# A change to a kernel

A Trainium2 kernel in raw Bass. Each change is traced through the code before it is run; then its result is given, and at the end why.

## The inputs

From the reference program:

~~~python
kernel_name = 'mk_gnn_preln_d2_gnn_r64_2385e5'
~~~

The reference program's inputs, by name, type and shape:

~~~text
x: float32 [50000, 96]
src: int32 [12500]
dst: int32 [12500]
edge_attr_96: float32 [12500, 96]
L0_gnn_W_self: float32 [96, 96]
L0_gnn_W_neigh: float32 [96, 96]
L0_gnn_b: float32 [96]
L1_gnn_W_edge: float32 [96, 96]
L1_gnn_b_edge: float32 [96]
L1_gnn_eps: float32 []
L1_gnn_W1: float32 [96, 96]
L1_gnn_b1: float32 [96]
L1_gnn_W2: float32 [96, 96]
L1_gnn_b2: float32 [96]
~~~

## The kernel

This version passes the check below. Parts that the changes do not touch are left out, as marked.

~~~python
from collections import Counter
from contextlib import ExitStack, contextmanager
import numpy as np
import concourse.bass as bass
from concourse import mybir
N_NODES = 50000
N_EDGES = 12500
H = 96
LN_EPS = 1e-5
P = 128
RING = 4
ACT_TILES = ((), (), (0, 1), (2, 3), (4, 5), (6, 7))
OWN_TILES = (8, 9)
HALF = 5
UNIT = 2 * HALF
COLS = HALF * P
K1 = H + 1
PAIRS = -(-N_NODES // (UNIT * P))
ROWS = N_NODES // (P * UNIT) * UNIT
SLOTS = -(-N_EDGES // (UNIT * P)) * UNIT * P
ETILES = SLOTS // P
EUNITS = ETILES // UNIT
CHUNKS = 2 * EUNITS
FULL_ROWS = N_EDGES // P
REST = N_EDGES - FULL_ROWS * P
MAP_ROWS = 80
BIG = 1 << 17
f32, bf16, i32 = mybir.dt.float32, mybir.dt.bfloat16, mybir.dt.int32
ALU = mybir.AluOpType
ACT = mybir.ActivationFunctionType
class Tally:
    def __init__(self):
        self.base, self.now, self.per, self.i = Counter(), Counter(), {}, None
    def at(self, name, k=1):
        fixed = self.base[name] + self.now[name] + k
        if self.i is None or not self.per.get(name):
            return fixed
        return self.i * self.per[name] + fixed
    def take(self, name, n=1):
        value = self.at(name)
        self.now[name] += n
        return value
    @contextmanager
    def loop(self, engine, times, per):
        self.base.update(self.now)
        self.now.clear()
        with engine.Fori(0, times) as i:
            self.i, self.per = i, per
            yield i
            for name, n in self.now.items():
                assert n == per.get(name, 0), (name, n, per.get(name))
        self.i, self.per = None, {}
        self.now.clear()
        for name, n in per.items():
            self.base[name] += n * times
LN_TICKS = 12
RSQRT_MAGIC = float(0x5F1FFFF9 - (1 << 22) - (1 << 30))
RSQRT_K, RSQRT_C = 0.703952253, 0.703952253 * 2.38924456
NODES_TWICE = {"F0": 6, "F1": 10, "F2": 4, "N0": 4, "N1": 4, "z1": 2, "z2": 2}
def build(nc, x, src, dst, edge_attr, w_self, w_neigh, b_self, w_edge, b_edge, eps, w1, b1, w2, b2, out):
    slot_of_node = nc.dram_tensor("slot_of_node", (N_NODES, 1), i32, kind="Internal").ap()
    x_slots = nc.dram_tensor("x_slots", (2 * EUNITS, P, UNIT * H), f32, kind="Internal").ap()
    table = [nc.dram_tensor(f"neigh_table{l}", (SLOTS, H), f32, kind="Internal").ap() for l in range(3)]
    edge_rows = nc.dram_tensor("edge_rows", (SLOTS, H), f32, kind="Internal").ap()
    with ExitStack() as ctx:
        def sb(name, shape, dt=f32):
            return ctx.enter_context(nc.sbuf_tensor(name, shape, dt))
        def sem(name):
            return ctx.enter_context(nc.semaphore(name))
        ident = sb("ident", [P, P])
        w_raw = sb("w_raw", [H, 5, H])
        WS = sb("WS", [K1, K1])
        WN = sb("WN", [K1, K1])
        WE = sb("WE", [K1, H])
        W1 = sb("W1", [K1, H])
        W1S = sb("W1S", [K1, H])
        W2 = sb("W2", [K1, H])
        eps1 = sb("eps1", [P, 1])
# ... lines 79 to 82 left out
        end_idx = sb("end_idx", [P, ETILES, 2], i32)
# ... lines 84 to 86 left out
        ering = sb("ering", [P, 2, UNIT, 2], i32)
        qring = sb("qring", [P, 2, UNIT], i32)
        R = sb("R", [P, RING, UNIT, H])
        z1 = sb("z1", [P, UNIT, K1])
        z2 = sb("z2", [P, UNIT, K1])
        ha = sb("ha", [K1, COLS])
        hb = sb("hb", [K1, COLS])
        ga = sb("ga", [K1, COLS])
        gb = sb("gb", [K1, COLS])
        state = sb("state", [K1, 2 * SLOTS])
        same = sb("same", [K1, SLOTS], bf16)
        xg = sb("xg", [P, 2, UNIT, H])
        G = sb("G", [P, 2, HALF, H])
        T = sb("T", [P, 2, HALF, H])
        S = sb("S", [K1, 2, COLS])
        rdeg = sb("rdeg", [P, ETILES])
        er = sb("er", [P, HALF, H])
        st = sb("st", [P, 2 * UNIT, 6])
        mean = sb("mean", [P, 2 * UNIT])
        diff = sb("diff", [P, 2 * UNIT])
        var = sb("var", [P, 2 * UNIT])
        rstd = sb("rstd", [P, 2 * UNIT])
        shift = sb("shift", [P, UNIT])
        F = {f"F{k}": ctx.enter_context(nc.psum_tensor(f"F{k}", [P, 1024], f32)) for k in range(3)}
        Nb = {f"N{k}": ctx.enter_context(nc.psum_tensor(f"N{k}", [P, 512], f32)) for k in range(2)}
        full = {k: sem(f"{k}_full") for k in (*F, *Nb)}
        done = {k: sem(f"{k}_done") for k in (*F, *Nb)}
        z_full = {k: sem(f"{k}_full") for k in ("z1", "z2", "z3")}
        z2_act = sem("z2_act")
        shift_ready = sem("shift_ready")
        ln_tick = sem("ln_tick")
# ... lines 118 to 122 left out
        idx_copied = sem("idx_copied")
        map_in = [sem(f"map_in{u}") for u in range(2)]
        q_in = [sem(f"q_in{u}") for u in range(2)]
        q_copied = sem("q_copied")
        pool_order = sem("pool_order")
        g_zero = [sem(f"g_zero{u}") for u in range(2)]
        g_in = [sem(f"g_in{u}") for u in range(2)]
        scanned = sem("scanned")
        deg_done = sem("deg_done")
# ... lines 132 to 147 left out
        edges_copied = sem("edges_copied")
        e_in = [sem(f"e_in{u}") for u in range(2)]
        state_copied = sem("state_copied")
        x1_tick = sem("x1_tick")
        h_mixed = sem("h_mixed")
        yo = [sem(f"yo{u}") for u in range(2)]
        def node_rows(t, pair):
            own = t[0:P * ROWS, :].rearrange("(p r) f -> p r f", p=P)
            return own[:, bass.ds(pair * UNIT, UNIT), :]
        def last_rows(t):
            return t[N_NODES - P * UNIT:N_NODES, :].rearrange("(p r) f -> p r f", p=P)
        def slot_rows(t, chunk):
            return t[bass.ds(chunk * COLS, COLS), :].rearrange("(t p) f -> p t f", p=P)
        block = ctx.enter_context(nc.Block())
        @block.sync
        def _(sp):
# ... lines 164 to 179 left out
            for m, b in ((WS, b_self), (WE, b_edge), (W1, b1), (W1S, b1), (W2, b2)):
                sp.dma_start(m[H:K1, 0:H], b.rearrange("(a f) -> a f", a=1)).then_inc(loaded_b, 16)
            sp.dma_start(eps1[:], eps.rearrange("(a f) -> a f", a=1).broadcast_to([P, 1])).then_inc(loaded_b, 16)
            dst_all = state[:, SLOTS:SLOTS + N_EDGES].bitcast(i32)
            dst_row = dst.rearrange("(a e) -> a e", a=1)
# ... lines 185 to 192 left out
            def nodes(i, k, load=True, sage=True, last=False):
                if load:
                    sp.wait_ge(y_out[k], 16 * (i + 1))
                    rows = last_rows(x) if last else node_rows(x, 4 * i + 4 + k)
                    sp.dma_start(R[:, k], rows).then_inc(x_in[k], 16)
                t.take("N1", int(sage))
                sp.wait_ge(done["N1"], t.take("N1") + 1)
                b = (k + 1) % RING
                if last and not load:
                    for j in range(RING):
                        sp.wait_ge(y_out[j], 16 * (PAIRS // RING - (j == b)))
                rows = last_rows(out) if last and not load else node_rows(out, 4 * i + 1 + k)
                sp.dma_start(rows, R[:, b]).then_inc(y_out[b], 16)
            t.take("N1")
            nodes(-1, 3, load=False)
            TURNS = PAIRS // RING - 1
# ... lines 209 to 217 left out
            with t2.loop(sp, EUNITS, {"u": 1}) as i:
                for u in range(2):
                    sp.wait_ge(xg_in[u], 16 * UNIT * t2.at("u"))
                    sp.dma_start(x_slots[bass.ds(2 * i + u, 1), :, :].rearrange("a p c -> (a p) c"),
                                 xg[:, u].rearrange("p t f -> p (t f)")).then_inc(xg_out[u], 16)
                t2.take("u")
            for l in range(3):
                with t.loop(sp, EUNITS, {"T": 2}) as i:
                    for u in range(2):
                        sp.wait_ge(t_full, t.take("T"))
                        sp.dma_start(slot_rows(table[l], 2 * i + u), T[:, u]).then_inc(t_out[u], 16)
            sp.wait_ge(t_out[0], 16 * 3 * EUNITS)
            sp.wait_ge(t_out[1], 16 * 3 * EUNITS)
            sp.wait_ge(xg_out[0], 16 * EUNITS)
            sp.wait_ge(xg_out[1], 16 * EUNITS)
            sp.wait_ge(edges_copied, 32)
            def last_loads(i, u):
                for k, j in ((0, i), (1, i + EUNITS)):
                    sp.dma_start(xg[:, 0, k * HALF:(k + 1) * HALF, :].rearrange("p t f -> p (t f)"),
                                 x_slots[bass.ds(j, 1), :, u * HALF * H:(u + 1) * HALF * H]
                                 .rearrange("a p c -> (a p) c")).then_inc(e_in[u], 16)
                sp.dma_start(T[:, 0], slot_rows(table[2], 2 * i + u)).then_inc(e_in[u], 16)
                sp.dma_start(er[:], slot_rows(edge_rows, 2 * i + u)).then_inc(e_in[u], 16)
            with t.loop(sp, EUNITS, {"N1": 4}) as i:
                for u in range(2):
                    sp.wait_ge(done["N1"], t.take("N1", 2))
                    last_loads(i, u)
            sp.wait_ge(yo[0], 16 * HALF * EUNITS)
            sp.wait_ge(yo[1], 16 * HALF * EUNITS)
        @block.gpsimd
        def _(pool):
            t = Tally()
            pool.memset(ident[:], 0.0).then_inc(consts_pool, 1)
            pool.memset(G[:], 0.0).then_inc(consts_pool, 1)
            pool.wait_ge(consts_pool, 2)
# ... lines 253 to 256 left out
            pool.wait_ge(consts_pool, 4)
            def order():
                pool.sem_inc(pool_order, 1)
            def copy_indices(to, of):
                pool.tensor_copy(to, of).then_inc(idx_copied, 1)
                pool.wait_ge(idx_copied, t.take("copy"))
                order()
            def map_unit(unit, u, first):
                if not first:
                    pool.wait_ge(map_in[u], 16 * UNIT * t.at("map", 0))
                    order()
                copy_indices(ering[:, u], end_idx[:, bass.ds(unit * UNIT, UNIT), :])
                for k in range(UNIT):
                    pool.indirect_dma_start(
                        out=slot_of_node, out_offset=bass.IndirectOffsetOnAxis(ap=ering[:, u, k, 0:1], axis=0),
                        in_=ering[:, u, k, 1:2], in_offset=None, bounds_check=N_NODES - 1,
                        oob_is_err=False).then_inc(map_in[u], 16)
            def map_lookup(unit, u):
                copy_indices(iring[:, u], x_idx[:, bass.ds(unit * UNIT, UNIT)])
                for k in range(UNIT):
                    pool.indirect_dma_start(
                        out=qring[:, u, k:k + 1], out_offset=None, in_=slot_of_node,
                        in_offset=bass.IndirectOffsetOnAxis(ap=iring[:, u, k:k + 1], axis=0),
                        bounds_check=N_NODES - 1, oob_is_err=False).then_inc(q_in[u], 16)
            def rows_unit(unit, u, first):
                if not first:
                    pool.wait_ge(xg_out[u], 16 * t.at("rows", 0))
                    order()
                    pool.wait_ge(zg_full, t.at("zg") - 2)
                    order()
                t.take("zg")
                copy_indices(iring[:, u], x_idx[:, bass.ds(unit * UNIT, UNIT)])
                for k in range(UNIT):
                    pool.indirect_dma_start(
                        out=xg[:, u, k, :], out_offset=None, in_=x,
                        in_offset=bass.IndirectOffsetOnAxis(ap=iring[:, u, k:k + 1], axis=0),
                        bounds_check=N_NODES - 1, oob_is_err=False).then_inc(xg_in[u], 16)
            pool.wait_ge(idx_ready, 3)
            pool.wait_ge(map_cleared, 16)
# ... lines 296 to 317 left out
                for u in range(2):
                    rows_unit(2 * i + 2 + u, u, False)
                t.take("rows")
            def neighbours(l, i, u):
                pool.wait_ge(g_zero[u], t.at("g"))
                order()
                copy_indices(iring[:, u, 0:HALF], q_idx[:, bass.ds((2 * i + u) * HALF, HALF)])
                for k in range(HALF):
                    pool.indirect_dma_start(
                        out=G[:, u, k, :], out_offset=None, in_=table[l],
                        in_offset=bass.IndirectOffsetOnAxis(ap=iring[:, u, k:k + 1], axis=0),
                        bounds_check=SLOTS - 1, oob_is_err=False).then_inc(g_in[u], 16)
            pool.wait_ge(q_copied, EUNITS)
            for u in range(2):
# ... lines 332 to 340 left out
            for b in range(RING):
                pool.wait_ge(y_out[b], 16 * (PAIRS // RING))
            for u in range(2):
                pool.wait_ge(t_out[u], 16 * EUNITS * 3)
            t.base["N1"] = 2 * PAIRS
            with t.loop(pool, EUNITS, {"copy": 4, "g": 1, "N1": 4}) as i:
                for u in range(2):
                    neighbours(2, i, u)
                    copy_indices(ering[:, u, 0:HALF], end_idx[:, bass.ds((2 * i + u) * HALF, HALF), :])
                    pool.wait_ge(done["N1"], t.take("N1", 2) + 2)
                    order()
                    for k in range(HALF):
                        pool.indirect_dma_start(
                            out=out, out_offset=bass.IndirectOffsetOnAxis(ap=ering[:, u, k, 0:1], axis=0),
                            in_=R[:, 2 + u, k, :], in_offset=None, bounds_check=N_NODES - 1,
                            oob_is_err=False).then_inc(yo[u], 16)
                t.take("g")
        @block.tensor
        def _(pe):
            t = Tally()
            def claim(name):
                pe.wait_ge(done[name], t.at(name))
            def fill(name, last):
                last.then_inc(full[name], 1)
                t.take(name)
            def transposes(name, z):
                for k in range(HALF):
                    last = nc.tensor.transpose(F[name][0:z.shape[2], k * P:(k + 1) * P], z[:, k, :], ident[:])
                fill(name, last)
            def wide(name, w, h, rows, more=()):
                for lo, n in ((0, 512), (512, COLS - 512)):
                    tiles = [k for k in range(HALF) if lo <= k * P < lo + n] if more else []
                    last = nc.tensor.matmul(F[name][0:rows, lo:lo + n], w, h[:, lo:lo + n] if not callable(h)
                                            else h(lo, n), start=True, stop=True)
                    for k in tiles:
                        last = nc.tensor.matmul(F[name][0:H, k * P:(k + 1) * P], more[k], ident[:],
                                                start=False, stop=True, skip_group_check=True)
                fill(name, last)
            def tall(name, h, w, width):
                for k in range(HALF):
                    last = nc.tensor.matmul(Nb[name][:, k * width:(k + 1) * width], h[:, k * P:(k + 1) * P], w,
                                            start=True, stop=True)
                fill(name, last)
            pe.wait_ge(consts_pool, 3)
            pe.wait_ge(loaded_w, 16 * 5)
            claim("F0")
            for n in range(5):
                last = nc.tensor.transpose(F["F0"][0:H, n * H:(n + 1) * H], w_raw[:, n, :],
                                           ident[0:H, 0:H])
            fill("F0", last)
            pe.wait_ge(rows_ready, 1)
            claim("N0")
            for k in range(3):
                last = nc.tensor.transpose(Nb["N0"][:, k * ETILES:(k + 1) * ETILES], rows_f[:, k, :],
                                           ident[0:ETILES, 0:ETILES])
            fill("N0", last)
            pe.wait_ge(weights_sb, 1)
            pe.wait_ge(loaded_b, 16 * 6)
            pe.wait_ge(consts_dve, 3)
            def nodes(first, second):
                if first:
                    pe.wait_ge(z_full["z1"], t.take("z1"))
                    claim("F0")
                    transposes("F0", z1[:, 0:HALF, :])
# ... lines 405 to 414 left out
                if second:
                    pe.wait_ge(z2_act, t.at("z2"))
                    pe.wait_ge(z_full["z2"], t.at("z2"))
                    t.take("z2")
                    claim("F2")
# ... lines 420 to 442 left out
            with t.loop(pe, EUNITS, {"F2": 4, "zg": 2}):
                for u in range(2):
                    pe.wait_ge(zg_full, t.take("zg"))
                    for half in range(2):
                        claim("F2")
                        transposes("F2", z1[:, half * HALF:(half + 1) * HALF, :])
            for l in range(3):
                def columns(side, c):
                    return lambda lo, n: state[:, bass.ds(side * SLOTS + c * COLS + lo, n)]
                pe.wait_ge(done["F2"], t.at("F2", 0) + 1)
                with t.loop(pe, EUNITS, {"F0": 2 * (l > 0), "N0": 2, "F1": 2 * (l < 2), "scan": 2, "T": 2,
                                         "g": int(l > 0)}) as i:
                    for u in range(2):
                        c = 2 * i + u
                        if l:
                            pe.wait_ge(g_in[u], 16 * HALF * t.at("g"))
                            claim("F0")
                            wide("F0", WS[:], columns(0, c), K1, [G[:, u, k, :] for k in range(HALF)])
                        pe.wait_ge(scanned, t.take("scan"))
                        claim("N0")
                        tall("N0", S[:, u], WN[:], K1)
                        if l < 2:
                            pe.wait_ge(t_full, t.take("T"))
                            claim("F1")
                            wide("F1", WS[:], columns(1, c), K1, [T[:, u, k, :] for k in range(HALF)])
                        else:
                            t.take("T")
                    t.take("g", int(l > 0))
            with t.loop(pe, EUNITS, {"F0": 2, "F1": 4, "F2": 4, "N0": 2, "N1": 4, "z3": 2, "hc": 2, "mix": 2,
                                     "e": 1}) as i:
                for u in range(2):
                    pe.wait_ge(state_copied, t.take("hc"))
                    claim("N0")
                    tall("N0", ha, WS[:, 0:H], H)
                    claim("N1")
                    tall("N1", hb, WS[:, 0:H], H)
                    pe.wait_ge(e_in[u], 16 * 4 * t.at("e"))
                    claim("F2")
                    transposes("F2", er[:, :, :])
                    pe.wait_ge(z_full["z3"], t.take("z3"))
                    claim("F0")
                    transposes("F0", z2[:, 0:HALF, :])
                    claim("F1")
                    transposes("F1", z2[:, HALF:UNIT, :])
                    claim("F2")
                    pe.wait_ge(done["F0"], t.at("F0"))
                    for lo, n in ((0, 512), (512, COLS - 512)):
                        nc.tensor.matmul(F["F2"][0:H, lo:lo + n], WE[:], ga[:, lo:lo + n], start=True, stop=False)
                        last = nc.tensor.matmul(F["F2"][0:H, lo:lo + n], ident[0:H, 0:H], ha[0:H, lo:lo + n],
                                                start=False, stop=True)
                    fill("F2", last)
                    pe.wait_ge(h_mixed, t.take("mix"))
                    claim("F1")
                    wide("F1", W1[:], gb, H)
                    claim("F1")
                    claim("N1")
                    tall("N1", gb, W2[:], H)
                t.take("e")
        @block.scalar
        def _(act):
            t = Tally()
            for name in F:
                act.sem_inc(done[name], 1)
            def drain(name, to, rows, relu=True):
                act.wait_ge(full[name], t.take(name))
                nc.scalar.activation(to, F[name][0:rows, 0:COLS], ACT.Relu if relu else ACT.Copy)\
                    .then_inc(done[name], 1)
            act.wait_ge(full["F0"], t.take("F0"))
            act.wait_ge(consts_dve, 3)
            for n, (m, w) in enumerate(((WS, 0), (WN, 1), (WE, 2), (W1, 3), (W2, 4))):
                last = nc.scalar.activation(m[0:H, 0:H], F["F0"][0:H, w * H:(w + 1) * H], ACT.Copy)
            last = nc.scalar.activation(W1S[0:H, :], F["F0"][0:H, 3 * H:4 * H], ACT.Copy)
            last.then_inc(done["F0"], 1)
            def normalise(rows, tiles):
                for k in tiles:
                    last = nc.scalar.activation(z2[:, k, 0:H], rows[:, k, :], ACT.Identity,
                                                bias=shift[:, k:k + 1], scale=rstd[:, k:k + 1])
                return last
            def nodes(b, first, second):
                for n, tiles in enumerate(ACT_TILES):
                    if first:
                        name, to = (("F0", ha), ("F1", hb))[n % 2]
                        drain(name, to[:], K1)
                    if second and tiles:
                        if not any(ACT_TILES[:n]):
                            act.wait_ge(shift_ready, t.take("shift"))
                        last = normalise(R[:, b], tiles)
                        if not any(ACT_TILES[n + 1:]):
                            last.then_inc(z2_act, 1)
                if second:
                    drain("F2", ga[:], K1)
# ... lines 534 to 542 left out
            with t.loop(act, EUNITS, {"F2": 4}) as i:
                for k in range(4):
                    if k == 0:
                        act.wait_ge(same_ready, 1)
                    drain("F2", state[:, bass.ds((4 * i + k) * COLS, COLS)], K1)
            for l in range(3):
                with t.loop(act, EUNITS, {"F0": 2 * (l > 0), "F1": 2 * (l < 2)}) as i:
                    for u in range(2):
# ... lines 551 to 553 left out
                        if l < 2:
                            drain("F1", state[:, bass.ds(SLOTS + c * COLS, COLS)], K1)
            act.wait_ge(done["F0"], t.at("F0", 0) + 1)
            act.wait_ge(done["F1"], t.at("F1", 0) + 1)
            t.base["N1"] = 2 * PAIRS
            with t.loop(act, EUNITS, {"F0": 2, "F1": 4, "F2": 4, "N1": 4}) as i:
                for u in range(2):
                    c = 2 * i + u
                    act.wait_ge(done["N1"], t.take("N1", 2))
                    nc.scalar.activation(ha[:], state[:, bass.ds(c * COLS, COLS)], ACT.Copy)
                    nc.scalar.activation(hb[:], state[:, bass.ds(SLOTS + c * COLS, COLS)], ACT.Copy)\
                        .then_inc(state_copied, 1)
                    drain("F2", ga[0:H, :], H, relu=False)
                    drain("F0", ha[:], K1)
                    drain("F1", hb[:], K1)
                    drain("F2", ga[0:H, :], H)
                    drain("F1", gb[0:H, :], H)
        @block.vector
        def _(dve):
            t = Tally()
# ... lines 574 to 587 left out
            nc.vector.memset(WS[:], 0.0)
            nc.vector.memset(same[:], 0.0).then_inc(consts_dve, 1)
            dve.wait_ge(consts_dve, 2)
            nc.vector.memset(WN[H:K1, H:K1], 1.0)
            nc.vector.memset(WS[H:K1, H:K1], 1.0).then_inc(consts_dve, 1)
            dve.wait_ge(done["F0"], 2)
            dve.wait_ge(loaded_b, 16 * 6)
            nc.vector.tensor_scalar(eps1[:], eps1[:], 1.0, None, ALU.add).then_inc(dve_prep, 1)
            dve.wait_ge(dve_prep, 1)
            nc.vector.tensor_scalar(W1S[0:H, :], W1S[0:H, :], eps1[0:H, :], None, ALU.mult).then_inc(weights_sb, 1)
            dve.wait_ge(loaded_rows, 16 * 6)
            nc.vector.tensor_copy(rows_f[:, 0, :], rows_i[:, 0, :])
            nc.vector.tensor_scalar(rows_f[:, 1, :], rows_i[:, 1, :], float(N_NODES - 1), None, ALU.min)
            nc.vector.tensor_tensor(cont[:], rows_i[:, 1, :], rows_i[:, 2, :], ALU.is_equal).then_inc(dve_prep, 1)
            dve.wait_ge(dve_prep, 2)
            nc.vector.tensor_scalar(cont[:], cont[:], float(BIG), None, ALU.mult).then_inc(dve_prep, 1)
            dve.wait_ge(dve_prep, 3)
            nc.vector.tensor_tensor(rows_f[:, 2, :], cont[:], rows_i[:, 1, :], ALU.add).then_inc(rows_ready, 1)
            dve.wait_ge(full["N0"], t.take("N0"))
            dve.wait_ge(consts_pool, 4)
            idx_t = Nb["N0"]
# ... lines 609 to 612 left out
            dve.sem_inc(done["N0"], 1)
# ... lines 614 to 617 left out
            def tick(last):
                last.then_inc(ln_tick, 1)
                dve.wait_ge(ln_tick, t.take("ln"))
            def statistics(rows, col):
                for k in range(UNIT):
                    last = nc.vector.bn_stats(st[:, col + k, :], rows[:, k, :])
                return last
            def moments(c):
                nc.vector.tensor_tensor(mean[:, c], st[:, c, 1], st[:, c, 4], ALU.add)
                nc.vector.tensor_tensor(diff[:, c], st[:, c, 1], st[:, c, 4], ALU.subtract)
                tick(nc.vector.scalar_tensor_tensor(out=var[:, c], in0=st[:, c, 2], scalar=H * LN_EPS,
                                                    in1=st[:, c, 5], op0=ALU.add, op1=ALU.add))
                nc.vector.tensor_scalar(mean[:, c], mean[:, c], 0.5, None, ALU.mult)
                tick(nc.vector.scalar_tensor_tensor(out=diff[:, c], in0=diff[:, c], scalar=-0.125, in1=diff[:, c],
                                                    op0=ALU.mult, op1=ALU.mult))
                tick(nc.vector.scalar_tensor_tensor(out=var[:, c], in0=var[:, c], scalar=-0.5 / H,
                                                    in1=diff[:, c], op0=ALU.mult, op1=ALU.add))
                tick(nc.vector.tensor_scalar(rstd[:, c].bitcast(i32), var[:, c].bitcast(i32), -0.5, RSQRT_MAGIC,
                                             ALU.mult, ALU.add))
                tick(nc.vector.scalar_tensor_tensor(out=diff[:, c], in0=var[:, c], scalar=3.0 * RSQRT_K,
                                                    in1=rstd[:, c], op0=ALU.mult, op1=ALU.mult))
                tick(nc.vector.tensor_tensor(diff[:, c], diff[:, c], rstd[:, c], ALU.mult))
                tick(nc.vector.scalar_tensor_tensor(out=rstd[:, c], in0=diff[:, c], scalar=1.5 * RSQRT_C,
                                                    in1=rstd[:, c], op0=ALU.add, op1=ALU.mult))
                tick(nc.vector.scalar_tensor_tensor(out=diff[:, c], in0=var[:, c], scalar=1.0 / 2.25,
                                                    in1=rstd[:, c], op0=ALU.mult, op1=ALU.mult))
                tick(nc.vector.tensor_tensor(diff[:, c], diff[:, c], rstd[:, c], ALU.mult))
                tick(nc.vector.scalar_tensor_tensor(out=diff[:, c], in0=diff[:, c], scalar=5.0 / 3.0,
                                                    in1=diff[:, c], op0=ALU.add, op1=ALU.mult))
                tick(nc.vector.scalar_tensor_tensor(out=rstd[:, c], in0=diff[:, c], scalar=1.25,
                                                    in1=rstd[:, c], op0=ALU.add, op1=ALU.mult))
            def normalise(rows, z, col, tiles=range(UNIT)):
                for k in tiles:
                    last = nc.vector.tensor_scalar(z[:, k, 0:H], rows[:, k, :], mean[:, col + k:col + k + 1],
                                                   rstd[:, col + k:col + k + 1], ALU.subtract, ALU.mult)
                return last
            def layernorm(rows, z):
                tick(statistics(rows, UNIT))
                moments(slice(UNIT, 2 * UNIT))
                return normalise(rows, z, UNIT)
            def add_rows(name, to, rows):
                dve.wait_ge(full[name], t.take(name))
                nc.vector.tensor_tensor(to, rows, Nb[name][:, 0:HALF * H].rearrange("p (t f) -> p t f", f=H),
                                        ALU.add).then_inc(done[name], 1)
# ... lines 662 to 722 left out
            def messages(l, c, u, first):
                if l:
                    dve.wait_ge(done["F0"], t.take("F0") + 1)
                scan(c, u, state[:, bass.ds(c * COLS, COLS)])
                if l:
                    nc.vector.memset(G[:, u], 0.0).then_inc(g_zero[u], 1)
                dve.wait_ge(full["N0"], t.take("N0"))
                sums = Nb["N0"][:, 0:HALF * K1].rearrange("p (t f) -> p t f", f=K1)
                if l == 0:
                    nc.vector.reciprocal(rdeg[:, bass.ds(c * HALF, HALF)], sums[:, :, H]).then_inc(deg_done, 1)
                    dve.wait_ge(deg_done, t.take("deg"))
                if not first:
                    dve.wait_ge(t_out[u], 16 * t.at("t_out", 0))
                    dve.wait_ge(full["F1"], t.at("F1", 0) - 1)
                t.take("F1", int(l < 2))
                nc.vector.tensor_tensor(T[:, u], sums[:, :, 0:H],
                                        rdeg[:, bass.ds(c * HALF, HALF)].unsqueeze(2).broadcast_to([P, HALF, H]),
                                        ALU.mult).then_inc(t_full, 1)
                dve.wait_ge(t_full, t.take("T"))
                dve.sem_inc(done["N0"], 1)
            t.take("F0")
            t.take("F0", 3 * PAIRS)
            for l in range(3):
# ... lines 746 to 753 left out
                with t.loop(dve, EUNITS - start, per) as i:
                    for u in range(2):
                        messages(l, 2 * i + 2 * start + u, u, False)
                    t.take("t_out")
            dve.wait_ge(y_out[2], 16 * (PAIRS // RING))
            dve.wait_ge(y_out[3], 16 * (PAIRS // RING))
            def last(c, u, first):
                dve.wait_ge(e_in[u], 16 * 4 * t.at("e"))
                add_rows("N0", xg[:, 0, lo], xg[:, 0, lo])
                add_rows("N1", xg[:, 0, hi], xg[:, 0, hi])
                dve.wait_ge(done["N1"], t.at("N1", 0) + 1)
                dve.wait_ge(g_in[u], 16 * HALF * (2 * EUNITS + t.at("e")))
                nc.vector.tensor_tensor(xg[:, 0, lo], xg[:, 0, lo], G[:, u], ALU.add)
                nc.vector.tensor_tensor(xg[:, 0, hi], xg[:, 0, hi], T[:, 0], ALU.add).then_inc(x1_tick, 1)
                dve.wait_ge(x1_tick, t.take("x1"))
                nc.vector.memset(G[:, u], 0.0).then_inc(g_zero[u], 1)
                layernorm(xg[:, 0], z2).then_inc(z_full["z3"], 1)
                dve.wait_ge(done["F2"], t.take("F2", 2) + 2)
                scan_rows(c, u)
                dve.wait_ge(done["F1"], t.take("F1", 2) + 1)
                dve.wait_ge(scanned, t.at("scan", 0))
                nc.vector.scalar_tensor_tensor(out=gb[0:H, :], in0=hb[0:H, :], scalar=eps1[0:H, :],
                                               in1=S[0:H, u], op0=ALU.mult, op1=ALU.add).then_inc(h_mixed, 1)
                if not first:
                    dve.wait_ge(yo[u], 16 * HALF * t.at("e", 0))
                add_rows("N1", R[:, 2 + u, lo], xg[:, 0, hi])
            def scan_rows(c, u):
                dve.wait_ge(scanned, t.at("scan", 0))
                nc.vector.tensor_tensor_scan(S[0:H, u], same[0:H, bass.ds(c * COLS, COLS)], ga[0:H, :],
                                             S[0:H, 1 - u, COLS - 1:COLS], ALU.mult, ALU.add)\
                    .then_inc(scanned, 1)
                t.take("scan")
            per = {"e": 1, "N0": 2, "N1": 4, "x1": 2, "ln": 2 * LN_TICKS, "F2": 4, "F1": 4, "scan": 2}
            for u in range(2):
                last(u, u, True)
            t.take("e")
            with t.loop(dve, EUNITS - 1, per) as i:
                for u in range(2):
                    last(2 * i + 2 + u, u, False)
                t.take("e")
_INS = ["x", "src", "dst", "edge_attr_96", "L0_gnn_W_self", "L0_gnn_W_neigh", "L0_gnn_b", "L1_gnn_W_edge",
        "L1_gnn_b_edge", "L1_gnn_eps", "L1_gnn_W1", "L1_gnn_b1", "L1_gnn_W2", "L1_gnn_b2"]
def kernel(**inputs):
    import concourse.bacc as bacc
    from concourse.bass_utils import run_bass_kernel_spmd
    nc = bacc.Bacc("TRN2", target_bir_lowering=False, num_devices=1)
    arrays, args = {}, []
    for name in _INS:
        a = np.ascontiguousarray(inputs[name])
        if a.ndim == 0:
            a = a.reshape(1)
        arrays["in_" + name] = a
        args.append(nc.dram_tensor("in_" + name, a.shape, mybir.dt.from_np(a.dtype), kind="ExternalInput").ap())
    out = nc.dram_tensor("out", (N_NODES, H), f32, kind="ExternalOutput").ap()
    (x, src, dst, edge_attr, w_self, w_neigh, b, w_edge, b_edge, eps, w1, b1, w2, b2) = args
    build(nc, x, src, dst, edge_attr, w_self, w_neigh, b, w_edge, b_edge, eps, w1, b1, w2, b2, out)
    return run_bass_kernel_spmd(nc, [arrays], core_ids=[0]).results[0]["out"]
~~~

## The check

Each version is built for the chip and then run in the instruction-level simulator with its race detector on. The run must end, and the outputs must be finite and agree with the reference within bounds. A version can fail by a data race, a semaphore race, a deadlock, NaN or inf, wrong values, a read of memory that it has not written, or a refusal by the build. The simulator fills memory that was never written with NaN and refuses most reads of bytes that still belong to an earlier tile. The race detector takes semaphore waits and drains, with what follows from them, as order. Queue order serves between TensorE's matmuls and transposes, except in the row-tile case below; on another engine it does not order a compute instruction's write after an earlier compute instruction's read, whatever the distance. It also counts as data races, when nothing orders them, two engines on one PSUM bank and 32-partition quadrant, reads included; two matmuls from different row tiles of one tiling mode into one bank and quadrant; and two Pool instructions in which different Q7 cores both read or both write the same 16 partitions, the cores being counted from each operand's start partition. A wait on an engine's compute instruction covers its earlier compute instructions. Most reads of SBUF or PSUM bytes last written under another tensor's name are refused, padding included.

## Change 1, to the kernel above

~~~diff
--- before.py
+++ after.py
@@ -8,6 +8,7 @@
 H = 96
 LN_EPS = 1e-5
 P = 128
+LAST_ACT = range(5)
 RING = 4
 ACT_TILES = ((), (), (0, 1), (2, 3), (4, 5), (6, 7))
 OWN_TILES = (8, 9)
@@ -56,6 +57,8 @@
 LN_TICKS = 12
 RSQRT_MAGIC = float(0x5F1FFFF9 - (1 << 22) - (1 << 30))
 RSQRT_K, RSQRT_C = 0.703952253, 0.703952253 * 2.38924456
+N1_LAST = 2 * PAIRS
+F2_LAST = 2 * PAIRS + 4 * EUNITS
 NODES_TWICE = {"F0": 6, "F1": 10, "F2": 4, "N0": 4, "N1": 4, "z1": 2, "z2": 2}
 def build(nc, x, src, dst, edge_attr, w_self, w_neigh, b_self, w_edge, b_edge, eps, w1, b1, w2, b2, out):
     slot_of_node = nc.dram_tensor("slot_of_node", (N_NODES, 1), i32, kind="Internal").ap()
@@ -100,7 +103,7 @@
         T = sb("T", [P, 2, HALF, H])
         S = sb("S", [K1, 2, COLS])
         rdeg = sb("rdeg", [P, ETILES])
-        er = sb("er", [P, HALF, H])
+        er = sb("er", [P, 2, HALF, H])
         st = sb("st", [P, 2 * UNIT, 6])
         mean = sb("mean", [P, 2 * UNIT])
         diff = sb("diff", [P, 2 * UNIT])
@@ -111,7 +114,7 @@
         Nb = {f"N{k}": ctx.enter_context(nc.psum_tensor(f"N{k}", [P, 512], f32)) for k in range(2)}
         full = {k: sem(f"{k}_full") for k in (*F, *Nb)}
         done = {k: sem(f"{k}_done") for k in (*F, *Nb)}
-        z_full = {k: sem(f"{k}_full") for k in ("z1", "z2", "z3")}
+        z_full = {k: sem(f"{k}_full") for k in ("z1", "z2")}
         z2_act = sem("z2_act")
         shift_ready = sem("shift_ready")
         ln_tick = sem("ln_tick")
@@ -125,6 +128,7 @@
         q_in = [sem(f"q_in{u}") for u in range(2)]
         q_copied = sem("q_copied")
         pool_order = sem("pool_order")
+        act_order = sem("act_order")
         g_zero = [sem(f"g_zero{u}") for u in range(2)]
         g_in = [sem(f"g_in{u}") for u in range(2)]
         scanned = sem("scanned")
@@ -148,7 +152,6 @@
         edges_copied = sem("edges_copied")
         e_in = [sem(f"e_in{u}") for u in range(2)]
         state_copied = sem("state_copied")
-        x1_tick = sem("x1_tick")
         h_mixed = sem("h_mixed")
         yo = [sem(f"yo{u}") for u in range(2)]
         def node_rows(t, pair):
@@ -231,17 +234,24 @@
             sp.wait_ge(xg_out[0], 16 * EUNITS)
             sp.wait_ge(xg_out[1], 16 * EUNITS)
             sp.wait_ge(edges_copied, 32)
-            def last_loads(i, u):
-                for k, j in ((0, i), (1, i + EUNITS)):
-                    sp.dma_start(xg[:, 0, k * HALF:(k + 1) * HALF, :].rearrange("p t f -> p (t f)"),
+            def last_loads(turn, u, n1=None):
+                if n1 is not None:
+                    sp.wait_ge(done["N1"], n1)
+                for k, j in ((0, turn), (1, turn + EUNITS)):
+                    sp.dma_start(xg[:, u, k * HALF:(k + 1) * HALF, :].rearrange("p t f -> p (t f)"),
                                  x_slots[bass.ds(j, 1), :, u * HALF * H:(u + 1) * HALF * H]
                                  .rearrange("a p c -> (a p) c")).then_inc(e_in[u], 16)
-                sp.dma_start(T[:, 0], slot_rows(table[2], 2 * i + u)).then_inc(e_in[u], 16)
-                sp.dma_start(er[:], slot_rows(edge_rows, 2 * i + u)).then_inc(e_in[u], 16)
-            with t.loop(sp, EUNITS, {"N1": 4}) as i:
-                for u in range(2):
-                    sp.wait_ge(done["N1"], t.take("N1", 2))
-                    last_loads(i, u)
+                sp.dma_start(T[:, u], slot_rows(table[2], 2 * turn + u)).then_inc(e_in[u], 16)
+                if n1 is not None:
+                    sp.wait_ge(full["F2"], F2_LAST + 1 + 2 * (2 * turn + u - 2))
+                sp.dma_start(er[:, u], slot_rows(edge_rows, 2 * turn + u)).then_inc(e_in[u], 16)
+            last_loads(0, 0)
+            last_loads(0, 1)
+            last_loads(1, 0, N1_LAST + 2)
+            last_loads(1, 1, N1_LAST + 1 + 2)
+            with t.loop(sp, EUNITS - 2, {}) as i:
+                for u in range(2):
+                    last_loads(i + 2, u, N1_LAST + 1 + 2 * (2 * i + 2 + u))
             sp.wait_ge(yo[0], 16 * HALF * EUNITS)
             sp.wait_ge(yo[1], 16 * HALF * EUNITS)
         @block.gpsimd
@@ -318,8 +328,8 @@
                 for u in range(2):
                     rows_unit(2 * i + 2 + u, u, False)
                 t.take("rows")
-            def neighbours(l, i, u):
-                pool.wait_ge(g_zero[u], t.at("g"))
+            def neighbours(l, i, u, back=0):
+                pool.wait_ge(g_zero[u], t.at("g", 1 + back))
                 order()
                 copy_indices(iring[:, u, 0:HALF], q_idx[:, bass.ds((2 * i + u) * HALF, HALF)])
                 for k in range(HALF):
@@ -342,19 +352,37 @@
                 pool.wait_ge(y_out[b], 16 * (PAIRS // RING))
             for u in range(2):
                 pool.wait_ge(t_out[u], 16 * EUNITS * 3)
-            t.base["N1"] = 2 * PAIRS
-            with t.loop(pool, EUNITS, {"copy": 4, "g": 1, "N1": 4}) as i:
-                for u in range(2):
-                    neighbours(2, i, u)
-                    copy_indices(ering[:, u, 0:HALF], end_idx[:, bass.ds((2 * i + u) * HALF, HALF), :])
-                    pool.wait_ge(done["N1"], t.take("N1", 2) + 2)
+            def scatter(turn, u, first=False, final=False):
+                if not first:
+                    pool.wait_ge(yo[u], 16 * HALF * turn)
                     order()
-                    for k in range(HALF):
-                        pool.indirect_dma_start(
-                            out=out, out_offset=bass.IndirectOffsetOnAxis(ap=ering[:, u, k, 0:1], axis=0),
-                            in_=R[:, 2 + u, k, :], in_offset=None, bounds_check=N_NODES - 1,
-                            oob_is_err=False).then_inc(yo[u], 16)
+                copy_indices(ering[:, u, 0:HALF], end_idx[:, bass.ds((2 * turn + u) * HALF, HALF), :])
+                pool.wait_ge(done["N1"], N1_LAST + 1 + 2 * (2 * turn + u) + (2 if final else 3))
+                order()
+                for k in range(HALF):
+                    pool.indirect_dma_start(
+                        out=out, out_offset=bass.IndirectOffsetOnAxis(ap=ering[:, u, k, 0:1], axis=0),
+                        in_=R[:, 2 + u, k, :], in_offset=None, bounds_check=N_NODES - 1,
+                        oob_is_err=False).then_inc(yo[u], 16)
+            neighbours(2, 0, 0)
+            neighbours(2, 0, 1)
+            t.take("g")
+            neighbours(2, 1, 0)
+            def turn_round(turn, first=False):
                 t.take("g")
+                neighbours(2, turn + 1, 1, -1)
+                scatter(turn, 0, first)
+                neighbours(2, turn + 2, 0)
+                scatter(turn, 1, first)
+            turn_round(0, True)
+            with t.loop(pool, EUNITS - 3, {"copy": 4, "g": 1}) as i:
+                turn_round(i + 1)
+            t.take("g")
+            neighbours(2, EUNITS - 1, 1, -1)
+            scatter(EUNITS - 2, 0)
+            scatter(EUNITS - 2, 1)
+            scatter(EUNITS - 1, 0)
+            scatter(EUNITS - 1, 1, final=True)
         @block.tensor
         def _(pe):
             t = Tally()
@@ -376,10 +404,13 @@
                         last = nc.tensor.matmul(F[name][0:H, k * P:(k + 1) * P], more[k], ident[:],
                                                 start=False, stop=True, skip_group_check=True)
                 fill(name, last)
-            def tall(name, h, w, width):
+            def tall(name, h, w, width, rows=None):
+                if rows is not None:
+                    nc.tensor.matmul(Nb[name][:, 0:HALF * width], ident[:], rows.rearrange("p t f -> p (t f)"),
+                                     start=True, stop=True)
                 for k in range(HALF):
                     last = nc.tensor.matmul(Nb[name][:, k * width:(k + 1) * width], h[:, k * P:(k + 1) * P], w,
-                                            start=True, stop=True)
+                                            start=rows is None, stop=True, skip_group_check=rows is not None)
                 fill(name, last)
             pe.wait_ge(consts_pool, 3)
             pe.wait_ge(loaded_w, 16 * 5)
@@ -446,9 +477,9 @@
                     for half in range(2):
                         claim("F2")
                         transposes("F2", z1[:, half * HALF:(half + 1) * HALF, :])
+            def columns(side, c):
+                return lambda lo, n: state[:, bass.ds(side * SLOTS + c * COLS + lo, n)]
             for l in range(3):
-                def columns(side, c):
-                    return lambda lo, n: state[:, bass.ds(side * SLOTS + c * COLS + lo, n)]
                 pe.wait_ge(done["F2"], t.at("F2", 0) + 1)
                 with t.loop(pe, EUNITS, {"F0": 2 * (l > 0), "N0": 2, "F1": 2 * (l < 2), "scan": 2, "T": 2,
                                          "g": int(l > 0)}) as i:
@@ -468,43 +499,60 @@
                         else:
                             t.take("T")
                     t.take("g", int(l > 0))
-            with t.loop(pe, EUNITS, {"F0": 2, "F1": 4, "F2": 4, "N0": 2, "N1": 4, "z3": 2, "hc": 2, "mix": 2,
-                                     "e": 1}) as i:
-                for u in range(2):
+            def last_step(turn, u, a, b, c):
+                if a:
                     pe.wait_ge(state_copied, t.take("hc"))
+                    pe.wait_ge(g_in[u], 16 * HALF * (2 * EUNITS + turn + 1))
                     claim("N0")
-                    tall("N0", ha, WS[:, 0:H], H)
+                    tall("N0", ha, WS[:, 0:H], H, G[:, u])
+                if c:
+                    claim("F1")
                     claim("N1")
-                    tall("N1", hb, WS[:, 0:H], H)
-                    pe.wait_ge(e_in[u], 16 * 4 * t.at("e"))
-                    claim("F2")
-                    transposes("F2", er[:, :, :])
-                    pe.wait_ge(z_full["z3"], t.take("z3"))
+                    tall("N1", gb, W2[:], H)
+                if a:
+                    pe.wait_ge(e_in[u], 16 * 4 * (turn + 1))
+                    claim("N1")
+                    tall("N1", hb, WS[:, 0:H], H, T[:, u])
+                if b:
+                    pe.wait_ge(z2_act, t.take("z2"))
+                    pe.wait_ge(z_full["z2"], t.at("z2", 0))
                     claim("F0")
                     transposes("F0", z2[:, 0:HALF, :])
                     claim("F1")
                     transposes("F1", z2[:, HALF:UNIT, :])
                     claim("F2")
                     pe.wait_ge(done["F0"], t.at("F0"))
+                    h = columns(0, 2 * turn + u - 1)
                     for lo, n in ((0, 512), (512, COLS - 512)):
                         nc.tensor.matmul(F["F2"][0:H, lo:lo + n], WE[:], ga[:, lo:lo + n], start=True, stop=False)
-                        last = nc.tensor.matmul(F["F2"][0:H, lo:lo + n], ident[0:H, 0:H], ha[0:H, lo:lo + n],
+                        last = nc.tensor.matmul(F["F2"][0:H, lo:lo + n], ident[0:K1, 0:H], h(lo, n),
                                                 start=False, stop=True)
                     fill("F2", last)
+                if a:
+                    claim("F2")
+                    transposes("F2", er[:, u])
+                if b:
                     pe.wait_ge(h_mixed, t.take("mix"))
                     claim("F1")
                     wide("F1", W1[:], gb, H)
-                    claim("F1")
-                    claim("N1")
-                    tall("N1", gb, W2[:], H)
-                t.take("e")
+            for turn in range(2):
+                for u in range(2):
+                    last_step(turn, u, True, turn + u > 0, turn > 0)
+            with t.loop(pe, EUNITS - 2, {"F0": 2, "F1": 4, "F2": 4, "N0": 2, "N1": 4, "z2": 2, "hc": 2,
+                                         "mix": 2}) as i:
+                for u in range(2):
+                    last_step(i + 2, u, True, True, True)
+            last_step(EUNITS, 0, False, True, True)
+            last_step(EUNITS, 1, False, False, True)
         @block.scalar
         def _(act):
             t = Tally()
             for name in F:
                 act.sem_inc(done[name], 1)
-            def drain(name, to, rows, relu=True):
+            def drain(name, to, rows, relu=True, order=False):
                 act.wait_ge(full[name], t.take(name))
+                if order:
+                    act.sem_inc(act_order, 1)
                 nc.scalar.activation(to, F[name][0:rows, 0:COLS], ACT.Relu if relu else ACT.Copy)\
                     .then_inc(done[name], 1)
             act.wait_ge(full["F0"], t.take("F0"))
@@ -555,19 +603,38 @@
                             drain("F1", state[:, bass.ds(SLOTS + c * COLS, COLS)], K1)
             act.wait_ge(done["F0"], t.at("F0", 0) + 1)
             act.wait_ge(done["F1"], t.at("F1", 0) + 1)
-            t.base["N1"] = 2 * PAIRS
-            with t.loop(act, EUNITS, {"F0": 2, "F1": 4, "F2": 4, "N1": 4}) as i:
-                for u in range(2):
-                    c = 2 * i + u
-                    act.wait_ge(done["N1"], t.take("N1", 2))
-                    nc.scalar.activation(ha[:], state[:, bass.ds(c * COLS, COLS)], ACT.Copy)
-                    nc.scalar.activation(hb[:], state[:, bass.ds(SLOTS + c * COLS, COLS)], ACT.Copy)\
-                        .then_inc(state_copied, 1)
+            def copy_states(q):
+                nc.scalar.activation(ha[:], state[:, bass.ds(q * COLS, COLS)], ACT.Copy)
+                nc.scalar.activation(hb[:], state[:, bass.ds(SLOTS + q * COLS, COLS)], ACT.Copy)\
+                    .then_inc(state_copied, 1)
+            def last_step(turn, u, a, b, more=True):
+                q = 2 * turn + u
+                if b:
+                    drain("F0", state[:, bass.ds((q - 1) * COLS, COLS)], K1)
+                    drain("F1", state[:, bass.ds(SLOTS + (q - 1) * COLS, COLS)], K1)
+                    drain("F2", state[0:H, bass.ds((q - 1) * COLS, COLS)], H, order=True)
+                if a:
                     drain("F2", ga[0:H, :], H, relu=False)
-                    drain("F0", ha[:], K1)
-                    drain("F1", hb[:], K1)
-                    drain("F2", ga[0:H, :], H)
+                    act.wait_ge(full["N1"], t.take("N1", 2))
+                    if more:
+                        copy_states(q + 1)
+                    act.wait_ge(shift_ready, t.take("shift"))
+                    normalise(R[:, u], LAST_ACT).then_inc(z2_act, 1)
+                if b:
                     drain("F1", gb[0:H, :], H)
+            copy_states(0)
+            t.base["N1"] = N1_LAST
+            last_step(0, 0, True, False)
+            t.base["N1"] = N1_LAST - 1
+            last_step(0, 1, True, True)
+            last_step(1, 0, True, True)
+            last_step(1, 1, True, True)
+            with t.loop(act, EUNITS - 3, {"F0": 2, "F1": 4, "F2": 4, "N1": 4, "shift": 2}) as i:
+                for u in range(2):
+                    last_step(i + 2, u, True, True)
+            last_step(EUNITS - 1, 0, True, True)
+            last_step(EUNITS - 1, 1, True, True, more=False)
+            last_step(EUNITS, 0, False, True)
         @block.vector
         def _(dve):
             t = Tally()
@@ -757,40 +824,49 @@
                     t.take("t_out")
             dve.wait_ge(y_out[2], 16 * (PAIRS // RING))
             dve.wait_ge(y_out[3], 16 * (PAIRS // RING))
-            def last(c, u, first):
-                dve.wait_ge(e_in[u], 16 * 4 * t.at("e"))
-                add_rows("N0", xg[:, 0, lo], xg[:, 0, lo])
-                add_rows("N1", xg[:, 0, hi], xg[:, 0, hi])
-                dve.wait_ge(done["N1"], t.at("N1", 0) + 1)
-                dve.wait_ge(g_in[u], 16 * HALF * (2 * EUNITS + t.at("e")))
-                nc.vector.tensor_tensor(xg[:, 0, lo], xg[:, 0, lo], G[:, u], ALU.add)
-                nc.vector.tensor_tensor(xg[:, 0, hi], xg[:, 0, hi], T[:, 0], ALU.add).then_inc(x1_tick, 1)
-                dve.wait_ge(x1_tick, t.take("x1"))
-                nc.vector.memset(G[:, u], 0.0).then_inc(g_zero[u], 1)
-                layernorm(xg[:, 0], z2).then_inc(z_full["z3"], 1)
-                dve.wait_ge(done["F2"], t.take("F2", 2) + 2)
-                scan_rows(c, u)
-                dve.wait_ge(done["F1"], t.take("F1", 2) + 1)
-                dve.wait_ge(scanned, t.at("scan", 0))
-                nc.vector.scalar_tensor_tensor(out=gb[0:H, :], in0=hb[0:H, :], scalar=eps1[0:H, :],
-                                               in1=S[0:H, u], op0=ALU.mult, op1=ALU.add).then_inc(h_mixed, 1)
-                if not first:
-                    dve.wait_ge(yo[u], 16 * HALF * t.at("e", 0))
-                add_rows("N1", R[:, 2 + u, lo], xg[:, 0, hi])
-            def scan_rows(c, u):
-                dve.wait_ge(scanned, t.at("scan", 0))
-                nc.vector.tensor_tensor_scan(S[0:H, u], same[0:H, bass.ds(c * COLS, COLS)], ga[0:H, :],
-                                             S[0:H, 1 - u, COLS - 1:COLS], ALU.mult, ALU.add)\
-                    .then_inc(scanned, 1)
-                t.take("scan")
-            per = {"e": 1, "N0": 2, "N1": 4, "x1": 2, "ln": 2 * LN_TICKS, "F2": 4, "F1": 4, "scan": 2}
-            for u in range(2):
-                last(u, u, True)
-            t.take("e")
-            with t.loop(dve, EUNITS - 1, per) as i:
-                for u in range(2):
-                    last(2 * i + 2 + u, u, False)
-                t.take("e")
+            def last_step(turn, u, a, b, c, reused=True):
+                if a:
+                    dve.wait_ge(e_in[u], 16 * 4 * (turn + 1))
+                    add_rows("N0", R[:, u, lo], xg[:, u, lo])
+                if c:
+                    if reused:
+                        dve.wait_ge(yo[u], 16 * HALF * (turn - 1))
+                    add_rows("N1", R[:, 2 + u, lo], R[:, u, hi])
+                if a:
+                    add_rows("N1", R[:, u, hi], xg[:, u, hi])
+                    nc.vector.memset(G[:, u], 0.0).then_inc(g_zero[u], 1)
+                    dve.wait_ge(done["N1"], t.at("N1", 0) + 1)
+                    tick(statistics(R[:, u], 0))
+                    dve.wait_ge(z2_act, t.take("z2_act"))
+                    moments(slice(0, UNIT))
+                    nc.vector.scalar_tensor_tensor(out=shift[:], in0=mean[:, 0:UNIT], scalar=-1.0,
+                                                   in1=rstd[:, 0:UNIT], op0=ALU.mult, op1=ALU.mult)\
+                        .then_inc(shift_ready, 1)
+                if b:
+                    q = 2 * turn + u - 1
+                    dve.wait_ge(done["F2"], t.take("F2", 1) + 1)
+                    dve.wait_ge(scanned, t.at("scan", 0))
+                    nc.vector.tensor_tensor_scan(S[0:H, 1 - u], same[0:H, bass.ds(q * COLS, COLS)],
+                                                 state[0:H, bass.ds(q * COLS, COLS)], S[0:H, u, COLS - 1:COLS],
+                                                 ALU.mult, ALU.add).then_inc(scanned, 1)
+                    dve.wait_ge(scanned, t.take("scan"))
+                    dve.wait_ge(done["F1"], t.take("F1", 2) + 1)
+                    nc.vector.scalar_tensor_tensor(out=gb[0:H, :], in0=state[0:H, bass.ds(SLOTS + q * COLS, COLS)],
+                                                   scalar=eps1[0:H, :], in1=S[0:H, 1 - u], op0=ALU.mult,
+                                                   op1=ALU.add).then_inc(h_mixed, 1)
+                if a:
+                    t.take("F2", 1)
+                    own = [k for k in range(UNIT) if k not in LAST_ACT]
+                    normalise(R[:, u], z2, 0, own).then_inc(z_full["z2"], 1)
+            for turn in range(2):
+                for u in range(2):
+                    last_step(turn, u, True, turn + u > 0, turn > 0, reused=False)
+            with t.loop(dve, EUNITS - 2, {"N0": 2, "N1": 4, "ln": 2 * LN_TICKS, "F2": 4, "F1": 4, "scan": 2,
+                                          "z2_act": 2}) as i:
+                for u in range(2):
+                    last_step(i + 2, u, True, True, True)
+            last_step(EUNITS, 0, False, True, True)
+            last_step(EUNITS, 1, False, False, True)
 _INS = ["x", "src", "dst", "edge_attr_96", "L0_gnn_W_self", "L0_gnn_W_neigh", "L0_gnn_b", "L1_gnn_W_edge",
         "L1_gnn_b_edge", "L1_gnn_eps", "L1_gnn_W1", "L1_gnn_b1", "L1_gnn_W2", "L1_gnn_b2"]
 def kernel(**inputs):
~~~

### Trace

1. Hunks in order.
- Constants: `LAST_ACT`, `N1_LAST`, `F2_LAST`.
- `er` gains a second slot. `z3` and `x1_tick` go; `act_order` comes.
- SP: `last_loads` fills `xg[:, u]`, `T[:, u]`, `er[:, u]`, one turn ahead.
- Pool: `neighbours` gets `back`; `scatter` and `turn_round` stagger the gathers and scatters.
- PE: `tall` gets `rows`, adding G or T through `ident`; `last_step` is pipelined as a (chunk s), b (chunk s-1), c (chunk s-2).
- ACT: drains go into `state`; `copy_states` runs one chunk ahead; LN tiles 0-4 move to ACT.
- DVE: x1 lives in `R[:, u]`; there is a scan over `state`, and a `z2_act` wait.

2. Sizes. PAIRS = 40, SLOTS = 12800, EUNITS = 10, so steps s run from 0 to 21. `er` grows by 1920 bytes; the printed tensors come to about 190 KB against 208 KiB, so a space sum is not needed.

3. `done["N1"]` values. The old DVE wait `t.at("N1", 0) + 1` shows that done is one above the number of fills. PE fills N1 once in each of steps 0 and 1, then twice (gb, hb). So through step s >= 1 there are 2s fills, and gb of step s is fill 2s-1.
- SP `N1_LAST + 2` means fill 1 (chunk 0 consumed); `N1_LAST + 1 + 2` means fill 2. Loop i=0,u=0 waits for 4 fills, which is step 2. i=7,u=1 waits for 2*17 = 34 fills, step 17, before chunk 19 loads. Right.
- Scatter of chunk q needs fill 2(q+2)-1 = 2q+3, as written. Chunk 18 needs fill 39, made at step 20; chunk 19 is fill 40 = 2*19+2, the `final` case.
- ACT: step 0 takes N1_LAST+1. With the base lowered by one and 2 already taken, step 1 waits for +2 and step 2 for +4. These are the hb fills, so `copy_states(q + 1)` follows PE's reads of `ha` and `hb`.

4. F2. `NODES_TWICE` gives 2 per pair, and the slot phase gives 4*EUNITS, which makes `F2_LAST`. Step 0 fills er (1); step s fills the message (2s), then er (2s+1). SP for chunk 2 waits for 1 and chunk 3 for 3: er of chunks 0 and 1 already transposed. On DVE the old wait `t.take("F2", 2) + 2` equalled done after two fills, so the base is F2_LAST. At step 1 one take has passed, and the wait is F2_LAST+2+1, meaning two fills drained. Step 2 gives +5, four fills. The message of chunk s-1 is in `state` before the scan.

5. G. The old first last-phase gather waited for base+1. New turn 0 waits for the same; turn 1 u=0 for base+2; turn 1 u=1, after a second take with back=-1, for base+2. In the loop at i, `neighbours(2, i + 2, 1, -1)` waits for base+3+i and `neighbours(2, i + 3, 0)` for base+4+i. After 7 trips, turn 9 u=1 waits for base+10. Every value is base+turn+1. Copies per trip are 2+2 = 4.
Can this stop the queues? `scatter(0, 0)` needs c of step 2, which sits behind a of step 2, whose gather (turn 1, u=0) was issued earlier. `scatter(0, 1)` needs step 3, whose gather heads the same round. DVE at step 4 waits for yo[0] = 80, from `scatter(0, 0)`. No cycle appears.

6. PE accumulation. `ident` times rows of [128, 480] fits a 512-column bank. It starts the group, then five matmuls with start=False add over those columns. The Trainium skill on PSUM says a matmul without the first flag adds where the bit is set, and the first one set all 480 columns. K of 97 against 128 makes no separate row tile. G is read after its `g_in` wait, T after `e_in`. `ident[0:K1, 0:H]` has a zero row 96, and `state` row 96 is finite, so the message sum is unchanged.

7. R. Slots 0 and 1 are now DVE outputs, yet DVE waits only `y_out[2]` and `y_out[3]`. Can step 0 overwrite a node store still reading R[:, 0]? Pool waits `y_out[b]` for all four before its gathers; PE waits `g_in[u]` before N0; DVE waits full N0 in `add_rows`. That chain orders it for both u.
Within a step, c reads `R[:, u, hi]` and a then writes it. PE's second `claim("N1")` waits for done by c's add, and DVE waits for the following full. The write is ordered after the read. ACT's read of R at step s-2 reaches PE by `z2_act` at step s-1, ahead of N0 at step s.

8. `state`, `gb`, `z2`. ACT writes F0 into chunk s-1 of `state` after its own copy read it: state_copied, PE's `hc` wait, then full F0 order them. The F2 drain over the same rows follows PE's read through full F2. DVE writes `gb` at b after waiting full N1 of c, hence after PE read the old `gb`. PE's `claim("F1")` before c covers ACT's relu into `gb`. ACT rewrites `z2` tiles 0-4 after draining F0 and F1; DVE writes tiles 5-9 after `done["F1"]`. Both PE transposes were finished by then.

9. Statistics. Are `mean` and `rstd` overwritten while the previous `normalise` reads them? For DVE's tiles, the wait `done["N1"], t.at("N1", 0) + 1` is met by its own later add, which covers the normalise. For ACT's tiles the guard is `dve.wait_ge(z2_act, t.take("z2_act"))`. It needs PAIRS at step 0, so a base of PAIRS-1. DVE's nodes code with that tally is left out; the value cannot be confirmed here, and no printed line contradicts it. ACT's `shift` and PE's `z2` tallies continue names printed in `nodes`. Ticks: 1+11 = 12, matching LN_TICKS.

10. Scan slots. Chunk q = 2*turn+u-1 has parity 1-u, so it writes S[1-u] from S[u], the old alternation; chunk 0 starts from S[1] as before. The `scanned` wait precedes the read by the gb operation. All operands start at partition 0, so the two-quadrant rule of the Vector page is not met.

11. Cross-engine order at a middle step 6. PE: N0, gb, hb, then F0/F1/F2 for chunk 5, er 6, W1. ACT: drains F0, F1, F2, er, then N1, shift, z2, gb. DVE: N0, two N1, shift, then the chunk 5 scan and mix. Each wait points to something earlier on its producer. Tail: ACT has `last_step(EUNITS, 0, False, True)`; PE and DVE have steps 20 and 21. Loop totals match: PE F1 4 and N1 4, ACT shift 2, DVE F2 4.

12. Weighing. Counts, slots and ends agree, and no race or cycle was found. The riskiest new access is DVE's write of R[:, 0:2], closed by Pool's `pool.wait_ge(y_out[b], 16 * (PAIRS // RING))` through `g_in`. The residual doubt is the unseen `z2_act` base. The forecast is a pass.

Verdict before the run: it passes the check (chance of passing: 80 in 100).

### Result

The version passed the check.

## Why change 1 passed

A near version failed with a data race:

~~~text
RaceCondition: Single-core race (core 0)
WRITE(ering) without proper synchronization with prior op READ(ering) that updates yo0 to 16, but this WRITE only waited on yo0 >= 0.
Prior Instruction I-1175 :  PL DMACopy out=[dt.float32@out_set:[[96, 50000], [1, 96]]] in=[dt.float32@R_set+1920:[[3840, 128], [1, 96]], dt.int32@ering_set:[[40, 128], [1, 1]], R[Pool_val_49999_1173]] queue=qPoolDynamic mode=Copy oob_is_err=False cce_op=AluOpType.bypass single_packet=False ant_dge_precooked=False  update:S[yo0]+=16
Current Instruction I-1152 :  PL TensorCopy out=[dt.int32@ering_set:[[40, 128], [1, 10]]] in=[dt.int32@end_idx_set:R[Pool_tmp_1161][[200, 128], [1, 10]]]  update:S[idx_copied]++1
~~~

From that version to this one:

~~~diff
--- before.py
+++ after.py
@@ -353,5 +353,8 @@
             for u in range(2):
                 pool.wait_ge(t_out[u], 16 * EUNITS * 3)
-            def scatter(turn, u, final=False):
+            def scatter(turn, u, first=False, final=False):
+                if not first:
+                    pool.wait_ge(yo[u], 16 * HALF * turn)
+                    order()
                 copy_indices(ering[:, u, 0:HALF], end_idx[:, bass.ds((2 * turn + u) * HALF, HALF), :])
                 pool.wait_ge(done["N1"], N1_LAST + 1 + 2 * (2 * turn + u) + (2 if final else 3))
@@ -366,10 +369,13 @@
             t.take("g")
             neighbours(2, 1, 0)
-            with t.loop(pool, EUNITS - 2, {"copy": 4, "g": 1}) as i:
+            def turn_round(turn, first=False):
                 t.take("g")
-                neighbours(2, i + 1, 1, -1)
-                scatter(i, 0)
-                neighbours(2, i + 2, 0)
-                scatter(i, 1)
+                neighbours(2, turn + 1, 1, -1)
+                scatter(turn, 0, first)
+                neighbours(2, turn + 2, 0)
+                scatter(turn, 1, first)
+            turn_round(0, True)
+            with t.loop(pool, EUNITS - 3, {"copy": 4, "g": 1}) as i:
+                turn_round(i + 1)
             t.take("g")
             neighbours(2, EUNITS - 1, 1, -1)
~~~

The place that could most easily have broken is the index buffer `ering`. In `scatter`, each copy rewrites `ering[:, u, 0:HALF]`, which the five indirect DMAs of the turn before still read as offsets. The wait on `done["N1"]` comes after the copy and so cannot protect it. DVE's own wait on `yo[u]` sits ahead of that same N1 add, so it also reaches Pool too late.

The line that holds it is `pool.wait_ge(yo[u], 16 * HALF * turn)`. It asks for 80 per completed turn, all from scatters already issued, so it adds no cycle. Turn 0 has no earlier scatter and is peeled as `turn_round(0, True)`.

The near version lacks the wait, and its message names the pair: I-1175 copies from `R_set+1920`, which is `R[:, 2, 0]`, reads `ering` as its offsets and updates `yo0` to 16; the copy I-1152 had waited only on `yo0 >= 0`.

The kernel before the change had no such wait. There Pool met `done["N1"]` of a chunk whose gather followed the scatter on the Pool queue; likely the checker took that as order. The DMA page says that two DMAs through the same engine are not ordered, and that the ordering an author has is the completion semaphore. The deciding rule comes from the message: rewriting must be ordered after the reader's completion, which here the wait on the reader's completion semaphore gives. What the near version does on a chip was not run.

The trace in hindsight. The forecast was right, but no step examined `ering`, the buffer on which the near version fails. Step 5 came closest: it recounted `g_zero`, and used "DVE at step 4 waits for yo[0] = 80" only to test for a cycle. Step 12 named the write of `R[:, 0:2]` as riskiest instead; that access does close as step 7 says.

Recounted: chunk 19 loads after 34 N1 fills, its scatter waits for fill 40, the last gather for base+10, and LN_TICKS is 1+11.

Step 9 rested on the left-out base of `z2_act`, and step 9 also continued the `shift` and `z2` tallies from partly unseen `nodes` code. The pass settles those bases for the simulator.

To carry over. When indirect DMAs are run ahead of their consumers, check for each index buffer that the copy rewriting it is ordered after the completion of the DMAs that last read it, as by a wait on their completion semaphore or on what follows from it, before the copy and not after it.
